# A change to a kernel

A Trainium2 kernel in raw Bass. Each change is traced through the code before it is run; then its result is given, and at the end why.

## The inputs

From the reference program:

~~~python
kernel_name = 'mk_seq_preln_d1_jaxref_r4_9e2440'
~~~

The reference program's inputs, by name, type and shape:

~~~text
L0_attn_x: float32 [2, 1024, 512]
L0_attn_wq: float32 [512, 512]
L0_attn_wk: float32 [512, 128]
L0_attn_wv: float32 [512, 128]
L0_attn_wo: float32 [512, 512]
L0_ffn_gate_W_packed: int32 [4096, 256]
L0_ffn_gate_scales: float32 [4096, 16]
L0_ffn_up_W_packed: int32 [4096, 256]
L0_ffn_up_scales: float32 [4096, 16]
L0_ffn_down_W_packed: int32 [512, 2048]
L0_ffn_down_scales: float32 [512, 128]
~~~

## The kernel

This version passes the check below. Parts that the changes do not touch are left out, as marked.

~~~python
from contextlib import ExitStack
import concourse.bass as bass
import numpy as np
from concourse import mybir
F32 = mybir.dt.float32
F32R = mybir.dt.float32r
BF16 = mybir.dt.bfloat16
FP8 = mybir.dt.float8e5
I32 = mybir.dt.int32
U32 = mybir.dt.uint32
ALU = mybir.AluOpType
ACT = mybir.ActivationFunctionType
AX_X = mybir.AxisListType.X
P = 128
B, T, D = 2, 1024, 512
HEADS, KV_HEADS, HD = 16, 4, 32
REP = HEADS // KV_HEADS
KV = KV_HEADS * HD
MLP, QBLOCK = 4096, 32
TILES = B * T // P
QT_TILES = T // P
DC = D // P
BANK = 512
EPS = 1e-5
MASKED = -1e30
VW = 2 * HD + 1
GELU_C, GELU_A = 0.7978845608028654, 0.044715
GROUP = 2 * P
GROUPS = MLP // GROUP
CHUNKS = B * T // BANK
WORDS = D // 2 * GROUP // P
CODE_SCALE = float(2 ** 14)
class Slots:
    def __init__(self, count, period, first, lag, lead=0):
        self.count, self.period, self.first, self.lag, self.lead = count, period, first, lag, lead
    def run(self, eng, emit):
        loops = (self.count - self.first) // self.period
        for j in range(-self.lead, self.first):
            emit(0, j)
        with eng.Fori(0, loops) as k:
            for j in range(self.first, self.first + self.period):
                emit(k, j)
        for j in range(self.first, self.count + self.lag - loops * self.period):
            emit(loops, j)
    def live(self, k, j):
        return not isinstance(k, int) or 0 <= self.period * k + j < self.count
def wait(eng, sem, value):
    if not isinstance(value, int) or value > 0:
        eng.wait_ge(sem, value)
def block_kernel(nc, x_in, wq_in, wk_in, wv_in, wo_in, rope_in, codes_in, scales_in, out):
    with ExitStack() as ctx:
        def sem(name):
            return ctx.enter_context(nc.semaphore(name))
        def in_scope(scope):
            return lambda name, cols, dt=F32: scope.enter_context(nc.sbuf_tensor(name, [P, cols], dt))
        sb = in_scope(ctx)
        x_res = sb("x_res", TILES * D)
        ident = sb("ident", P)
        ident_r = sb("ident_r", P, F32R)
# ... lines 60 to 70 left out
        neg_part = [sb(f"neg_part{r}", REP * 2) for r in range(2)]
        neg_max = sb("neg_max", REP)
        max_parts = [sb(f"max_parts{r}", REP * 2, F32R) for r in range(4)]
        inv_sum = [sb(f"inv_sum{r}", REP) for r in range(2)]
        with ExitStack() as scope_c:
            sb = in_scope(scope_c)
            q_nat = sb("q_nat", KV_HEADS * TILES * P)
# ... lines 78 to 80 left out
            with ExitStack() as scope_ab:
                sb = in_scope(scope_ab)
                v_parts = sb("v_parts", KV_HEADS * TILES * VW, F32R)
                k_stack = sb("k_stack", KV_HEADS * TILES * P, F32R)
                with ExitStack() as scope_a:
                    sb = in_scope(scope_a)
                    W = D + 2 * KV
# ... lines 88 to 96 left out
                k_blocks = sb("k_blocks", T, F32R)
                v_blocks = sb("v_blocks", QT_TILES * VW, F32R)
                probs = [sb(f"probs{r}", BANK) for r in range(4)]
                probs_hi = [sb(f"probs_hi{r}", BANK, F32R) for r in range(4)]
                probs_lo = [sb(f"probs_lo{r}", BANK, F32R) for r in range(4)]
                out_t = [sb(f"out_t{r}", BANK) for r in range(2)]
                part_hi = [sb(f"part_hi{r}", P) for r in range(2)]
                part_lo = [sb(f"part_lo{r}", P) for r in range(2)]
                q_parts = [sb(f"q_parts{r}", REP * 4 * HD, F32R) for r in range(2)]
                q_stack = [sb(f"q_stack{r}", REP * P, F32R) for r in range(QT_TILES)]
            with ExitStack() as scope_d:
                sb = in_scope(scope_d)
                xt_hi = sb("xt_hi", DC * B * T, F32R)
                xt_lo = sb("xt_lo", DC * B * T, F32R)
                wg_hi, wg_lo = [None, None], [None, None]
# ... lines 112 to 118 left out
        sb = in_scope(ctx)
# ... lines 120 to 124 left out
        psum = ctx.enter_context(nc.psum_tensor("psum", [P, 8 * BANK], F32))
        def bank(n, cols=BANK, at=0):
            return psum[:, n * BANK + at:n * BANK + at + cols]
        x_in_dma = [sem("x_in_dma0"), sem("x_in_dma1")]
        w_dma, rope_dma, wo_dma = sem("w_dma"), sem("rope_dma"), sem("wo_dma")
        consts = sem("consts")
# ... lines 131 to 136 left out
        b_q_hi, b_q_parts, b_qt_ps, b_qt_sb = sem("b_q_hi"), sem("b_q_parts"), sem("b_qt_ps"), sem("b_qt_sb")
        b_by_query, b_part_max, b_max, b_max_hi, b_max_parts, b_mt_ps, b_mt_sb = (sem("b_" + n) for n in (
            "by_query", "part_max", "max", "max_hi", "max_parts", "mt_ps", "mt_sb"))
        b_by_key, b_exp, b_pv = sem("b_by_key"), sem("b_exp"), sem("b_pv")
        b_hi = [sem("b_hi_even"), sem("b_hi_odd")]
        b_lo = [sem("b_lo_even"), sem("b_lo_odd")]
        b_k_dma, b_v_dma = ([sem(f"b_{n}_dma{half}") for half in range(2)] for n in "kv")
        b_out_sb, b_out_ps, b_inv, b_scaled, b_out = (sem("b_" + n) for n in (
            "out_sb", "out_ps", "inv", "scaled", "out"))
        c_attn, c_at_ps, c_at_hi, c_at_lo, c_proj, c_x, c_stats, c_mean, c_veps, c_rstd, c_xn, c_xt_ps, c_xt_hi, \
            c_xt_lo = (sem("c_" + n) for n in ("attn", "at_ps", "at_hi", "at_lo", "proj", "x", "stats", "mean",
                                               "veps", "rstd", "xn", "xt_ps", "xt_hi", "xt_lo"))
        codes_dma, scales_dma = sem("codes_dma"), sem("scales_dma")
# ... lines 150 to 153 left out
        out_dma = sem("out_dma")
        waits_of_pool, waits_of_dve = sem("waits_of_pool"), sem("waits_of_dve")
        passed = {}
        def wait_apart(eng, sem, value):
            wait(eng, sem, value)
            if not isinstance(value, int):
                eng.sem_inc(passed[eng.engine])
        def f32(ap):
            return ap.bitcast(F32)
        def by_g(ap, cols):
            return ap.rearrange("p (g c) -> p g c", g=KV_HEADS, c=cols)
        w_raw = q_nat[:, 0:DC * W]
        wo_raw = [t[:] for t in (*xn, *attn)]
        A = Slots(TILES, period=4, first=6, lag=4)
        def v_part(t, part):
            return by_g(v_parts[:], TILES * VW)[:, :, bass.ds(t * VW + part * HD, HD)]
        def x_tile(t):
            return x_res[:, bass.ds(t * D, D)]
        PAIR_CHUNKS = QT_TILES * (QT_TILES + 1) // 2
        UNITS = KV_HEADS * B * QT_TILES
        BS = Slots(KV_HEADS * B * PAIR_CHUNKS, period=PAIR_CHUNKS, first=10, lag=8, lead=25)
        LEAD_PARTS, LEAD_QUERIES, LEAD_QUERIES_SB = 24, 22, 21
        LEAD_BY_QUERY, LEAD_MAXIMA, LEAD_MAXIMA_SB = 14, 5, 4
        assert (LEAD_QUERIES - LEAD_MAXIMA) % PAIR_CHUNKS not in {
            (a * (a + 1) - b * (b + 1)) // 2 % PAIR_CHUNKS for a in range(QT_TILES) for b in range(QT_TILES)}
        FIRST_CHUNK = [i * (i + 1) // 2 for i in range(QT_TILES + 1)]
        def chunk(k, j):
            c = j % PAIR_CHUNKS
            i = max(i for i in range(QT_TILES) if FIRST_CHUNK[i] <= c)
            pair = k + j // PAIR_CHUNKS
            return pair, i, c - FIRST_CHUNK[i], QT_TILES * pair + i, PAIR_CHUNKS * k + j
        def unit_at(k, j):
            if not BS.live(k, j):
                return None
            pair, i, kb, u, _ = chunk(k, j)
            return (pair, i, u) if kb == 0 else None
        def units_before(k, j):
            if isinstance(k, int):
                j = min(j, PAIR_CHUNKS * (UNITS // QT_TILES - k))
                if PAIR_CHUNKS * k + j <= 0:
                    return 0
            return chunk(k, j - 1)[3] + 1
        def n_parts(i):
            return -(-(i + 1) * P // BANK)
        def pieces_of(i):
            out = []
            for c in range(n_parts(i)):
                keys = min((i + 1) * P - c * BANK, BANK)
                heads = min(REP, BANK // keys)
                out += [(range(h, h + heads), c, c * BANK, keys) for h in range(0, REP, heads)]
            return out
        PIECES_BEFORE = [sum(len(pieces_of(a)) for a in range(i)) for i in range(QT_TILES + 1)]
        def wo_part(k, j):
            return j + 8 if isinstance(k, int) and k == 0 and -8 <= j < DC - 8 else None
        def pieces_at(k, j):
            if not BS.live(k, j):
                return None, [], False
            pair, i, kb, u, _ = chunk(k, j)
            p = [(PIECES_BEFORE[-1] * pair + n, n % 2, *rest) for n, rest in enumerate(pieces_of(i), PIECES_BEFORE[i])]
            return (pair, i, u), p[len(p) * kb // (i + 1):len(p) * (kb + 1) // (i + 1)], kb == i
        C = Slots(TILES, period=2, first=6, lag=4)
        GROUP_ITEMS = CHUNKS * 2
        DS = Slots(GROUPS * GROUP_ITEMS, period=2 * GROUP_ITEMS, first=GROUP_ITEMS, lag=2)
        PIECE_AT = {2: 0, 4: 1, 6: 2}
        def piece(k, j):
            if j % GROUP_ITEMS in PIECE_AT and DS.live(k, j + GROUP_ITEMS):
                m = PIECE_AT[j % GROUP_ITEMS]
                g = j // GROUP_ITEMS + 1
                return m, g % 2, 6 * k + 3 * g + m
            return None
        def columns(buf, m):
            return buf[:, m * 2 * WORDS:(m + 1) * 2 * WORDS]
        CONSTS_A = 15
        def half_count(k, j):
            return PAIR_CHUNKS // 2 * k + j // 2 + 1
        block = ctx.enter_context(nc.Block())
        @block.sync
        def _(sp):
# ... lines 232 to 239 left out
            for c in range(DC):
                sp.dma_start(wo_raw[c], wo_in[c * P:(c + 1) * P, :]).then_inc(wo_dma, 16)
            sp.wait_ge(b_out, KV_HEADS * TILES)
            sp.wait_ge(wo_lo_done, DC)
            def load_group(g):
                sp.dma_start(codes[:], codes_in[bass.ds(g, 1), :, :].rearrange("g p w -> (g p) w")
                             ).then_inc(codes_dma, 16)
                sp.dma_start(scales[:], scales_in[bass.ds(g, 1), :, :].rearrange("g s w -> (g s) w").unsqueeze(1)
                             .broadcast_to([P // 16, 16, 3 * WORDS])).then_inc(scales_dma, 16)
# ... lines 249 to 259 left out
        def _(pool):
            passed[pool.engine] = waits_of_pool
            pool.memset(minus_half[:], -0.5).then_inc(consts, 1)
            pool.memset(ident[:], 0.0).then_inc(consts, 1)
            pool.memset(ident_bf[:], 0.0).then_inc(consts, 1)
            pool.memset(causal[:], 0.0).then_inc(consts, 1)
            pool.memset(causal_t[:], 0.0).then_inc(consts, 1)
            for r in range(2):
                first = by_g(k_parts[r][:], P)[:, :, 0:HD]
                pool.memset(f32(first), 0.0).then_inc(consts, 1)
            pool.wait_ge(consts, 7)
            for r in range(2):
                pool.memset(f32(by_g(k_parts[r][:], P)[:, :, 0:2]), 1.0).then_inc(consts, 1)
            v_ones = v_parts[:].rearrange("p (b c) -> p b c", c=VW)[:, :, VW - 1:VW]
            pool.memset(f32(v_ones), 1.0).then_inc(consts, 1)
            for m in (ident[:], ident_bf[:]):
                pool.affine_select(out=m, in_=m, compare_op=ALU.not_equal, fill=1.0, base=0,
                                   pattern=[[-1, P]], channel_multiplier=1).then_inc(consts, 1)
            pool.affine_select(out=causal[:], in_=causal[:], compare_op=ALU.is_ge, fill=MASKED, base=0,
                               pattern=[[-1, P]], channel_multiplier=1).then_inc(consts, 1)
            causal_t3 = causal_t[:].rearrange("p (h q) -> p h q", h=REP)
            pool.affine_select(out=causal_t3, in_=causal_t3, compare_op=ALU.is_ge, fill=MASKED, base=0,
                               pattern=[[0, REP], [1, P]], channel_multiplier=-1).then_inc(consts, 1)
            pool.wait_ge(consts, CONSTS_A - 1)
            pool.tensor_copy(ident_r[:], ident[:]).then_inc(consts, 1)
            def inverse_deviation(t, r, mean_sem, veps_sem, rstd_sem):
                wait_apart(pool, mean_sem, t + 1)
                pool.tensor_scalar(var_eps[:, r:r + 1], mean_var[:, 2 * r + 1:2 * r + 2], EPS, None,
                                   ALU.add).then_inc(veps_sem, 1)
                pool.wait_ge(veps_sem, t + 1)
                pool.tensor_tensor(rstd[:, r:r + 1], var_eps[:, r:r + 1], minus_half[:],
                                   ALU.pow).then_inc(rstd_sem, 1)
            def slot_a(k, j):
# ... lines 293 to 295 left out
                if A.live(k, j - 3):
# ... lines 297 to 314 left out
                    twice = k_nat[r][:].rearrange("p (g d) -> p g d", d=HD).unsqueeze(2).broadcast_to(
                        [P, KV_HEADS, 2, HD])
                    pool.tensor_copy(slots[:, :, 1:3, :], twice).then_inc(a_k_hi, 1)
                    pool.wait_ge(a_k_hi, t + 1)
                    pool.tensor_tensor(slots[:, :, 3, :], k_in, f32(slots[:, :, 1, :]),
                                       ALU.subtract).then_inc(a_k_parts, 1)
            A.run(pool, slot_a)
            pool.wait_ge(a_kt_sb, TILES)
            for r in range(2):
                pool.memset(f32(q_parts[r][:].rearrange("p (h c) -> p h c", h=REP)[:, :, 0:HD]), 0.0).then_inc(consts, 1)
            pool.wait_ge(consts, CONSTS_A + 2)
            def query_parts(pair, i, u):
                wait_apart(pool, b_qt_ps, u - 1)
                slots = q_parts[i % 2][:].rearrange("p (h s d) -> p h s d", h=REP, s=4)
                q_in = q_nat[:, bass.ds(u * P, P)].rearrange("p (h d) -> p h d", h=REP)
                pool.tensor_copy(slots[:, :, 1::2, :], q_in.unsqueeze(2).broadcast_to([P, REP, 2, HD])
                                 ).then_inc(b_q_hi, 1)
                wait_apart(pool, b_q_hi, u + 1)
                pool.tensor_tensor(slots[:, :, 2, :], q_in, f32(slots[:, :, 1, :]),
                                   ALU.subtract).then_inc(b_q_parts, 1)
            def load_blocks(pair, half):
                for dst, src, cols, done in ((k_blocks, k_stack, P, b_k_dma), (v_blocks, v_parts, VW, b_v_dma)):
                    n = QT_TILES // 2 * cols
                    pool.dma_start(dst[:, half * n:(half + 1) * n],
                                   src[:, bass.ds((2 * pair + half) * n, n)]).then_inc(done[half], 16)
            pool.wait_ge(a_rope, TILES)
            for half in range(2):
                load_blocks(0, half)
            def slot_b(k, j):
                if unit := unit_at(k, j + LEAD_PARTS):
                    query_parts(*unit)
                if BS.live(k, j - 1) and j % 2 == 1:
                    r = (j - 1) % 4
                    n = PAIR_CHUNKS * k + j - 1
                    pool.wait_ge(b_hi[0], half_count(k, j - 1))
                    pool.tensor_tensor(probs_lo[r][:], probs[r][:], f32(probs_hi[r][:]),
                                       ALU.subtract).then_inc(b_lo[0], 1)
                if BS.live(k, j - 4) and BS.live(k, j - 4 + PAIR_CHUNKS):
                    pair, i, kb, u, n = chunk(k, j - 4)
                    half = kb // (QT_TILES // 2)
                    if i == QT_TILES - 1 and kb % (QT_TILES // 2) == QT_TILES // 2 - 1:
                        pool.wait_ge(b_pv, n + 1)
                        load_blocks(pair + 1, half)
                if BS.live(k, j - 8):
                    pair, i, kb, u, n = chunk(k, j - 8)
                    if kb == i:
                        wait_apart(pool, b_scaled, u + 1)
                        pool.tensor_tensor(q_nat[:, bass.ds(u * P, P)], part_hi[i % 2][:], part_lo[i % 2][:],
                                           ALU.add).then_inc(b_out, 1)
            BS.run(pool, slot_b)
            pool.wait_ge(b_out, KV_HEADS * TILES)
            def weights_low(m, buf, n):
                pool.wait_ge(d_w_hi, n + 1)
                pool.tensor_tensor(columns(wg_lo[buf], m), w_full[:], f32(columns(wg_hi[buf], m)),
                                   ALU.subtract).then_inc(d_w_lo, 1)
            for m in range(3):
                weights_low(m, 0, m)
            def slot_c(k, j):
                t = 2 * k + j
                if C.live(k, j):
                    wait_apart(pool, c_at_ps, t - 1)
                    pool.tensor_copy(by_g(attn[j % 2][:], P),
                                     q_nat[:].rearrange("p (g c) -> p g c", g=KV_HEADS)[:, :, bass.ds(t * P, P)]
                                     ).then_inc(c_attn, 1)
                if C.live(k, j - 2):
                    inverse_deviation(t - 2, j % 2, c_mean, c_veps, c_rstd)
            C.run(pool, slot_c)
            def slot_d(k, j):
                s = DS.period * k + j
                if p := piece(k, j):
                    weights_low(*p)
                if DS.live(k, j):
                    pool.wait_ge(d_y_hi, s + 1)
                    pool.tensor_tensor(act_lo[j % 4][:], y_buf[j % 2][:], f32(act_hi[j % 4][:]),
                                       ALU.subtract).then_inc(d_y_lo, 1)
            DS.run(pool, slot_d)
        @block.scalar
        def _(act):
            w3 = w_raw.rearrange("p (c n) -> p c n", c=DC)
            for src, at, n in ((wq_in, 0, D), (wk_in, D, KV), (wv_in, D + KV, KV)):
                act.dma_start(w3[:, :, at:at + n], src.rearrange("(c p) n -> p c n", p=P)).then_inc(w_dma, 16)
            for b in range(B):
                act.dma_start(rope[:].rearrange("p (b n c) -> p b n c", b=B, n=QT_TILES)[:, b],
# ... lines 398 to 419 left out
            A.run(act, slot_a)
            def queries_out(pair, i, u):
                act.wait_ge(b_qt_ps, u + 1)
                act.activation(q_stack[i][:], bank(5), ACT.Copy).then_inc(b_qt_sb, 1)
            def maxima_out(pair, i, u):
                act.wait_ge(b_mt_ps, u + 1)
                act.activation(q_stack[i][0:2, :], psum[0:2, 5 * BANK:6 * BANK], ACT.Copy).then_inc(b_mt_sb, 1)
            def slot_b(k, j):
                if (c := wo_part(k, j)) is not None:
                    act.wait_ge(wo_dma, 16 * DC)
                    act.activation(wo_hi[:, c * D:(c + 1) * D], wo_raw[c], ACT.Copy).then_inc(wo_hi_done, 1)
                if unit := unit_at(k, j + LEAD_MAXIMA_SB):
                    maxima_out(*unit)
                if unit := unit_at(k, j + LEAD_QUERIES_SB):
                    queries_out(*unit)
                if BS.live(k, j):
                    pair, i, kb, u, n = chunk(k, j)
                    act.wait_ge(b_by_key, n + 1)
                    wait(act, b_pv, n - 3)
                    act.activation(probs[j % 4][:], bank(2 + j % 2), ACT.Exp).then_inc(b_exp, 1)
                    if j % 2 == 0:
                        act.wait_ge(b_exp, n + 1)
                        act.activation(probs_hi[j % 4][:], probs[j % 4][:], ACT.Copy).then_inc(b_hi[0], 1)
                if BS.live(k, j - 4):
                    pair, i, kb, u, n = chunk(k, j - 4)
                    if kb == i:
                        act.wait_ge(b_pv, n + 1)
                        wait(act, b_out_ps, u - 1)
                        act.activation(out_t[i % 2][0:VW, :], bank(4 + 3 * (i % 2))[0:VW, :],
                                       ACT.Copy).then_inc(b_out_sb, 1)
            BS.run(act, slot_b)
            def weights_high(m, buf, n):
                act.wait_ge(d_w, n + 1)
                act.activation(columns(wg_hi[buf], m), w_full[:], ACT.Copy).then_inc(d_w_hi, 1)
            for m in range(3):
                weights_high(m, 0, m)
            def slot_c(k, j):
                t = 2 * k + j
                if C.live(k, j - 1):
                    r = (j - 1) % 2
                    act.wait_ge(c_at_ps, t)
                    wait(act, c_proj, t - 2)
                    act.activation(lhs_hi[r][:], bank(r), ACT.Copy).then_inc(c_at_hi, 1)
                if C.live(k, j - 4):
                    act.wait_ge(c_xt_ps, t - 3)
                    act.activation(xt_hi[:].rearrange("p (c t) -> p c t", c=DC)[:, :, bass.ds((t - 4) * P, P)],
                                   bank(4 + j % 2).rearrange("p (c t) -> p c t", c=DC),
                                   ACT.Copy).then_inc(c_xt_hi, 1)
            C.run(act, slot_c)
            def slot_d(k, j):
# ... lines 470 to 477 left out
                if p := piece(k, j):
                    wait(act, d_down, DS.period * k + j // GROUP_ITEMS * GROUP_ITEMS)
                    weights_high(*p)
                if DS.live(k, j):
# ... lines 482 to 486 left out
        def _(dve):
            passed[dve.engine] = waits_of_dve
            def moments(t, r, r4, stats_sem, mean_sem):
                st = stats[:, 6 * r:6 * r + 6]
                dve.bn_stats(st, x_tile(t)).then_inc(stats_sem, 1)
                wait_apart(dve, stats_sem, t + 1)
                dve.bn_aggr(mean_var[:, 2 * r4:2 * r4 + 2], st).then_inc(mean_sem, 1)
            def normalise(t, r, r4, xn_sem):
                dve.tensor_scalar(xn[r][:], x_tile(t), mean_var[:, 2 * r4:2 * r4 + 1], rstd[:, r4:r4 + 1],
                                  ALU.subtract, ALU.mult).then_inc(xn_sem, 1)
            def slot_a(k, j):
# ... lines 498 to 509 left out
                if A.live(k, j - 3):
# ... lines 511 to 515 left out
                    for i, (at, n) in enumerate(((0, HEADS), (D, KV_HEADS))):
                        for which, dst in enumerate((by_cos[r], by_sin[r])):
                            table = rope[:, bass.ds((t - 3) * 4 * HD + (2 * i + which) * HD, HD)]
                            last = dve.tensor_tensor(
                                dst[:, at:at + n * HD].rearrange("p (h d) -> p h d", d=HD),
                                qk_raw[r][:, at:at + n * HD].rearrange("p (h d) -> p h d", d=HD),
                                table.unsqueeze(1).broadcast_to([P, n, HD]), ALU.mult)
                    last.then_inc(a_rope, 1)
                if A.live(k, j - 1):
                    r = (j - 1) % 2
                    dve.wait_ge(a_xt_hi, t)
                    dve.tensor_tensor(lhs_lo[r][:], bank(r), f32(lhs_hi[r][:]), ALU.subtract).then_inc(a_xt_lo, 1)
            A.run(dve, slot_a)
            def row_maxima(unit, its_pieces, last):
                pair, i, u = unit
                for n, r, heads, c, at, keys in its_pieces:
                    dve.wait_ge(b_by_query, n + 1)
                    dve.tensor_reduce(
                        neg_part[i % 2][:].rearrange("p (h c) -> p h c", h=REP)[:, heads.start:heads.stop, c],
                        bank(r, len(heads) * keys).rearrange("p (h k) -> p h k", h=len(heads)), axis=AX_X,
                        op=ALU.max, negate=True).then_inc(b_part_max, 1)
                if last:
                    dve.wait_ge(b_part_max, its_pieces[-1][0] + 1)
                    each = neg_part[i % 2][:].rearrange("p (h c) -> p h c", h=REP)[:, :, 0:n_parts(i)]
                    dve.tensor_reduce(neg_max[:], each, axis=AX_X, op=ALU.min).then_inc(b_max, 1)
                    dve.wait_ge(b_max, u + 1)
                    wait(dve, b_mt_ps, u - 3)
                    both = max_parts[i % 4][:].rearrange("p (h s) -> p h s", h=REP)
                    dve.tensor_copy(both[:, :, 0], neg_max[:]).then_inc(b_max_hi, 1)
                    dve.wait_ge(b_max_hi, u + 1)
                    dve.tensor_tensor(both[:, :, 1], neg_max[:], f32(both[:, :, 0]),
                                      ALU.subtract).then_inc(b_max_parts, 1)
            def slot_b(k, j):
                if (c := wo_part(k, j)) is not None:
                    part = slice(c * D, (c + 1) * D)
                    dve.wait_ge(wo_hi_done, c + 1)
                    dve.tensor_tensor(wo_lo[:, part], wo_raw[c], f32(wo_hi[:, part]),
                                      ALU.subtract).then_inc(wo_lo_done, 1)
                unit, its_pieces, last = pieces_at(k, j + LEAD_BY_QUERY)
                if unit:
                    row_maxima(unit, its_pieces, last)
                if BS.live(k, j - 1) and j % 2 == 0:
                    r = (j - 1) % 4
                    dve.wait_ge(b_exp, PAIR_CHUNKS * k + j)
                    dve.tensor_copy(probs_hi[r][:], probs[r][:]).then_inc(b_hi[1], 1)
                    dve.wait_ge(b_hi[1], half_count(k, j - 1))
                    dve.tensor_tensor(probs_lo[r][:], probs[r][:], f32(probs_hi[r][:]),
                                      ALU.subtract).then_inc(b_lo[1], 1)
                if BS.live(k, j - 7):
                    pair, i, kb, u, n = chunk(k, j - 7)
                    if kb == i:
                        out3 = bank(6, REP * VW).rearrange("p (h c) -> p h c", h=REP)
                        inv = inv_sum[i % 2]
                        dve.wait_ge(b_out_ps, u + 1)
                        dve.reciprocal(inv[:], out3[:, :, VW - 1]).then_inc(b_inv, 1)
                        dve.wait_ge(b_inv, u + 1)
                        wait(dve, b_out, u - 1)
                        inv3 = inv[:].unsqueeze(2).broadcast_to([P, REP, HD])
                        for dst, at in ((part_hi, 0), (part_lo, HD)):
                            last = dve.tensor_tensor(dst[i % 2][:].rearrange("p (h d) -> p h d", h=REP),
                                                     out3[:, :, at:at + HD], inv3, ALU.mult)
                        last.then_inc(b_scaled, 1)
            BS.run(dve, slot_b)
            def unpack(m, n, group_count):
                if m == 0:
                    dve.wait_ge(codes_dma, group_count)
# ... lines 582 to 597 left out
                for nibble in range(2):
                    last = dve.scalar_tensor_tensor(w_full[:, nibble * WORDS:(nibble + 1) * WORDS],
                                                    value[:, 2 * nibble, :], CODE_SCALE,
                                                    scales[:, m * WORDS:(m + 1) * WORDS], ALU.mult, ALU.mult)
                last.then_inc(d_w, 1)
            for m in range(3):
                unpack(m, m, 16)
# ... lines 605 to 649 left out
        def _(pe):
            pe.wait_ge(consts, CONSTS_A)
            pe.wait_ge(w_lo_done, 1)
            def split_product(dst, lhs, rhs, first=True, last=True, n=DC):
                for c in range(n):
                    for q, (a, b) in enumerate(((0, 0), (0, 1), (1, 0))):
                        mm = pe.matmul(dst, lhs(a, c), rhs(b, c), start=first and c == 0 and q == 0,
                                       stop=last and c == n - 1 and q == 2)
                return mm
            def slot_a(k, j):
                t = A.period * k + j
                if A.live(k, j - 1):
# ... lines 662 to 664 left out
                    for c in range(DC):
                        tr = pe.transpose(bank(r, P, c * P), xn[r][:, c * P:(c + 1) * P], ident[:])
                    tr.then_inc(a_xt_ps, 1)
                if A.live(k, j - 2):
                    r = j % 2
# ... lines 670 to 673 left out
                    for dst, at, n in ((bank(2 + 2 * r), 0, D), (bank(3 + 2 * r, 2 * KV), D, 2 * KV)):
                        mm = split_product(
                            dst, lambda a, c: (lhs_hi, lhs_lo)[a][r][:, c * P:(c + 1) * P],
                            lambda b, c: (w_hi, w_lo)[b][:, c * W + at:c * W + at + n])
                    mm.then_inc(a_qkv_ps, 1)
                if A.live(k, j - 4):
                    r = j % 2
                    pe.wait_ge(a_k_parts, t - 3)
                    wait(pe, a_kt_sb, t - 5)
                    for g in range(KV_HEADS):
                        tr = pe.transpose(bank(6 + r, P, g * P), f32(k_parts[r][:, g * P:(g + 1) * P]), ident[:])
                    tr.then_inc(a_kt_ps, 1)
            A.run(pe, slot_a)
            pe.wait_ge(a_kt_sb, TILES)
            def queries(pair, i, u, maxima_before):
                pe.wait_ge(b_q_parts, u + 1)
                wait(pe, b_qt_sb, u)
                wait(pe, b_mt_sb, maxima_before)
                for h in range(REP):
                    tr = pe.transpose(bank(5, P, h * P), f32(q_parts[i % 2][:, h * P:(h + 1) * P]), ident[:])
                tr.then_inc(b_qt_ps, 1)
            def maxima(pair, i, u, queries_before):
                pe.wait_ge(b_max_parts, u + 1)
                wait(pe, b_qt_sb, queries_before)
                wait(pe, b_mt_sb, u)
                for h in range(REP):
                    tr = pe.matmul(psum[0:2, 5 * BANK + h * P:5 * BANK + (h + 1) * P],
                                   max_parts[i % 4][:, 2 * h:2 * h + 2], ident_r[:], start=True, stop=True)
                tr.then_inc(b_mt_ps, 1)
            def scores_by_query(unit, its_pieces):
                pair, i, u = unit
                for n, r, heads, c, at, keys in its_pieces:
                    pe.wait_ge(b_qt_sb, u + 1)
                    wait(pe, b_part_max, n - 1)
                    diagonal = at + keys == (i + 1) * P
                    for place, h in enumerate(heads):
                        mm = pe.matmul(bank(r, keys, place * keys), q_stack[i][:, h * P:(h + 1) * P],
                                       k_stack[:, bass.ds(pair * T + at, keys)], start=True, stop=not diagonal)
                        if diagonal:
                            mm = pe.matmul(bank(r, P, (place + 1) * keys - P), ident_bf[:], causal[:],
                                           start=False, stop=True)
                    mm.then_inc(b_by_query, 1)
            def slot_b(k, j):
                if unit := unit_at(k, j + LEAD_MAXIMA):
                    maxima(*unit, units_before(k, j + LEAD_QUERIES))
                if unit := unit_at(k, j + LEAD_QUERIES):
                    queries(*unit, units_before(k, j + LEAD_MAXIMA))
                if BS.live(k, j):
                    pair, i, kb, u, n = chunk(k, j)
                    if kb == 0:
                        pe.wait_ge(b_mt_sb, u + 1)
                    if kb == i:
                        pe.wait_ge(b_k_dma[kb // (QT_TILES // 2)], 16 * (pair + 1))
                    wait(pe, b_exp, n - 1)
                    mm = pe.matmul(bank(2 + j % 2), k_blocks[:, kb * P:(kb + 1) * P], q_stack[i][:],
                                   start=True, stop=kb != i)
                    if kb == i:
                        mm = pe.matmul(bank(2 + j % 2), ident_bf[:], causal_t[:], start=False, stop=True)
                    mm.then_inc(b_by_key, 1)
                unit, its_pieces, _ = pieces_at(k, j + LEAD_BY_QUERY)
                if unit:
                    scores_by_query(unit, its_pieces)
                if BS.live(k, j - 3):
                    pair, i, kb, u, n = chunk(k, j - 3)
                    if kb == 0:
                        wait(pe, b_out_sb, u - 1)
                    if kb == i:
                        pe.wait_ge(b_v_dma[kb // (QT_TILES // 2)], 16 * (pair + 1))
                    r = (j - 3) % 4
                    pe.wait_ge(b_lo[r % 2], half_count(k, j - 3))
                    for q, part in enumerate((probs_hi, probs_lo)):
                        mm = pe.matmul(bank(4 + 3 * (i % 2))[0:VW, :], v_blocks[:, kb * VW:(kb + 1) * VW], part[r][:],
                                       start=kb == 0 and q == 0, stop=kb == i and q == 1)
                    mm.then_inc(b_pv, 1)
                if BS.live(k, j - 6):
                    pair, i, kb, u, n = chunk(k, j - 6)
                    if kb == i:
                        pe.wait_ge(b_out_sb, u + 1)
                        wait(pe, b_scaled, u)
                        for h in range(REP):
                            tr = pe.transpose(bank(6, VW, h * VW), out_t[i % 2][0:VW, h * P:(h + 1) * P],
                                              ident[0:VW, 0:VW])
                        tr.then_inc(b_out_ps, 1)
            BS.run(pe, slot_b)
            pe.wait_ge(wo_lo_done, DC)
            pe.wait_ge(b_out, KV_HEADS * TILES)
            def slot_c(k, j):
                t = 2 * k + j
                if C.live(k, j - 1):
# ... lines 763 to 765 left out
                    for c in range(DC):
                        tr = pe.transpose(bank(r, P, c * P), attn[r][:, c * P:(c + 1) * P], ident[:])
                    tr.then_inc(c_at_ps, 1)
                if C.live(k, j - 2):
                    r = j % 2
# ... lines 771 to 773 left out
                    mm = split_product(bank(2 + r), lambda a, c: (lhs_hi, lhs_lo)[a][r][:, c * P:(c + 1) * P],
                                       lambda b, c: (wo_hi, wo_lo)[b][:, c * D:(c + 1) * D])
                    mm.then_inc(c_proj, 1)
                if C.live(k, j - 4):
                    r = j % 2
                    pe.wait_ge(c_xn, t - 3)
                    wait(pe, c_xt_lo, t - 5)
                    for c in range(DC):
                        half, parity = c // 2, c % 2
                        tr = pe.transpose(bank(4 + r, P, c * P),
                                          xn[r][:, half * 2 * P + parity:(half + 1) * 2 * P:2], ident[:])
                    tr.then_inc(c_xt_ps, 1)
            C.run(pe, slot_c)
            pe.wait_ge(c_xt_lo, TILES)
            def slot_d(k, j):
                s = DS.period * k + j
                if DS.live(k, j):
                    g, chunk, half = j // GROUP_ITEMS, j // 2 % CHUNKS, j % 2
                    wait(pe, d_y, s - 1)
                    for m, done in ((0, d_gate), (1, d_up)):
                        if j % GROUP_ITEMS == 0:
                            pe.wait_ge(d_w_lo, 6 * k + 3 * g + m + 1)
                        split_product(
# ... lines 797 to 800 left out
                            lambda b, c: (xt_hi, xt_lo)[b][:, c * B * T + chunk * BANK:
                                                           c * B * T + (chunk + 1) * BANK]).then_inc(done, 1)
                if DS.live(k, j - 2):
                    i = j - 2
# ... lines 805 to 818 left out
def rope_tables():
    freqs = (1.0 / np.float32(10000.0) ** (np.arange(0, HD, 2, dtype=np.float32) / np.float32(HD))).astype(np.float32)
    angle = np.arange(T, dtype=np.float32)[:, None] * freqs[None, :]
    cos, sin = np.cos(angle), np.sin(angle)
    q = np.concatenate([cos, cos, sin, -sin], axis=1)
    return np.concatenate([q, q / np.float32(np.sqrt(HD))], axis=1).astype(np.float32)
def kernel(**inputs):
# ... lines 826 to 828 left out
    pair, blocks = P, GROUP // QBLOCK
# ... lines 830 to 844 left out
    args = [nc.dram_tensor(f"in_{n}", v.shape, mybir.dt.from_np(v.dtype), kind="ExternalInput").ap()
            for n, v in arrays.items()]
    out = nc.dram_tensor("out", (B * T, D), F32, kind="ExternalOutput").ap()
# ... lines 848 to 851 left out
~~~

## The check

Each version is built for the chip and then run in the instruction-level simulator with its race detector on. The run must end, and the outputs must be finite and agree with the reference within bounds. A version can fail by a data race, a semaphore race, a deadlock, NaN or inf, wrong values, a read of memory that it has not written, or a refusal by the build. The simulator fills memory that was never written with NaN and refuses most reads of bytes that still belong to an earlier tile.

## Change 1, to the kernel above

~~~diff
--- before.py
+++ after.py
@@ -102,7 +102,7 @@
                 out_t = [sb(f"out_t{r}", BANK) for r in range(2)]
                 part_hi = [sb(f"part_hi{r}", P) for r in range(2)]
                 part_lo = [sb(f"part_lo{r}", P) for r in range(2)]
-                q_parts = [sb(f"q_parts{r}", REP * 4 * HD, F32R) for r in range(2)]
+                q_parts = [sb(f"q_parts{r}", REP * 4 * HD, F32R) for r in range(4)]
                 q_stack = [sb(f"q_stack{r}", REP * P, F32R) for r in range(QT_TILES)]
             with ExitStack() as scope_d:
                 sb = in_scope(scope_d)
@@ -140,7 +140,7 @@
         b_by_key, b_exp, b_pv = sem("b_by_key"), sem("b_exp"), sem("b_pv")
         b_hi = [sem("b_hi_even"), sem("b_hi_odd")]
         b_lo = [sem("b_lo_even"), sem("b_lo_odd")]
-        b_k_dma, b_v_dma = ([sem(f"b_{n}_dma{half}") for half in range(2)] for n in "kv")
+        b_k_dma, b_v_dma = ([sem(f"b_{n}_dma{group}") for group in range(3)] for n in "kv")
         b_out_sb, b_out_ps, b_inv, b_scaled, b_out = (sem("b_" + n) for n in (
             "out_sb", "out_ps", "inv", "scaled", "out"))
         c_attn, c_at_ps, c_at_hi, c_at_lo, c_proj, c_x, c_stats, c_mean, c_veps, c_rstd, c_xn, c_xt_ps, c_xt_hi, \
@@ -169,19 +169,20 @@
             return by_g(v_parts[:], TILES * VW)[:, :, bass.ds(t * VW + part * HD, HD)]
         def x_tile(t):
             return x_res[:, bass.ds(t * D, D)]
+        ORDER = (0, 7, 1, 6, 2, 5, 3, 4)
+        PLACE = [ORDER.index(i) for i in range(QT_TILES)]
+        FIRST_CHUNK = [sum(i + 1 for i in ORDER[:place]) for place in range(QT_TILES)]
+        BLOCK_GROUPS = ((0, 2), (2, 5), (5, 8))
+        GROUP_OF = {first: group for group, (first, _) in enumerate(BLOCK_GROUPS)}
         PAIR_CHUNKS = QT_TILES * (QT_TILES + 1) // 2
         UNITS = KV_HEADS * B * QT_TILES
-        BS = Slots(KV_HEADS * B * PAIR_CHUNKS, period=PAIR_CHUNKS, first=10, lag=8, lead=25)
-        LEAD_PARTS, LEAD_QUERIES, LEAD_QUERIES_SB = 24, 22, 21
-        LEAD_BY_QUERY, LEAD_MAXIMA, LEAD_MAXIMA_SB = 14, 5, 4
-        assert (LEAD_QUERIES - LEAD_MAXIMA) % PAIR_CHUNKS not in {
-            (a * (a + 1) - b * (b + 1)) // 2 % PAIR_CHUNKS for a in range(QT_TILES) for b in range(QT_TILES)}
-        FIRST_CHUNK = [i * (i + 1) // 2 for i in range(QT_TILES + 1)]
+        BS = Slots(KV_HEADS * B * PAIR_CHUNKS, period=PAIR_CHUNKS, first=8, lag=8, lead=28)
+        LEAD_PARTS, LEAD_QUERIES, LEAD_BY_QUERY, LEAD_MAXIMA = 26, 21, 15, 5
         def chunk(k, j):
             c = j % PAIR_CHUNKS
-            i = max(i for i in range(QT_TILES) if FIRST_CHUNK[i] <= c)
+            place = max(n for n in range(QT_TILES) if FIRST_CHUNK[n] <= c)
             pair = k + j // PAIR_CHUNKS
-            return pair, i, c - FIRST_CHUNK[i], QT_TILES * pair + i, PAIR_CHUNKS * k + j
+            return pair, ORDER[place], c - FIRST_CHUNK[place], QT_TILES * pair + place, PAIR_CHUNKS * k + j
         def unit_at(k, j):
             if not BS.live(k, j):
                 return None
@@ -202,14 +203,15 @@
                 heads = min(REP, BANK // keys)
                 out += [(range(h, h + heads), c, c * BANK, keys) for h in range(0, REP, heads)]
             return out
-        PIECES_BEFORE = [sum(len(pieces_of(a)) for a in range(i)) for i in range(QT_TILES + 1)]
+        PIECES_BEFORE = [sum(len(pieces_of(i)) for i in ORDER[:place]) for place in range(QT_TILES + 1)]
         def wo_part(k, j):
             return j + 8 if isinstance(k, int) and k == 0 and -8 <= j < DC - 8 else None
         def pieces_at(k, j):
             if not BS.live(k, j):
                 return None, [], False
             pair, i, kb, u, _ = chunk(k, j)
-            p = [(PIECES_BEFORE[-1] * pair + n, n % 2, *rest) for n, rest in enumerate(pieces_of(i), PIECES_BEFORE[i])]
+            p = [(PIECES_BEFORE[-1] * pair + n, n % 2, *rest) for n, rest in enumerate(
+                pieces_of(i), PIECES_BEFORE[PLACE[i]])]
             return (pair, i, u), p[len(p) * kb // (i + 1):len(p) * (kb + 1) // (i + 1)], kb == i
         C = Slots(TILES, period=2, first=6, lag=4)
         GROUP_ITEMS = CHUNKS * 2
@@ -320,26 +322,36 @@
                                        ALU.subtract).then_inc(a_k_parts, 1)
             A.run(pool, slot_a)
             pool.wait_ge(a_kt_sb, TILES)
-            for r in range(2):
+            for r in range(4):
                 pool.memset(f32(q_parts[r][:].rearrange("p (h c) -> p h c", h=REP)[:, :, 0:HD]), 0.0).then_inc(consts, 1)
-            pool.wait_ge(consts, CONSTS_A + 2)
+            pool.wait_ge(consts, CONSTS_A + 4)
             def query_parts(pair, i, u):
-                wait_apart(pool, b_qt_ps, u - 1)
-                slots = q_parts[i % 2][:].rearrange("p (h s d) -> p h s d", h=REP, s=4)
-                q_in = q_nat[:, bass.ds(u * P, P)].rearrange("p (h d) -> p h d", h=REP)
+                wait_apart(pool, b_qt_ps, u - 3)
+                slots = q_parts[PLACE[i] % 4][:].rearrange("p (h s d) -> p h s d", h=REP, s=4)
+                q_in = q_nat[:, bass.ds((QT_TILES * pair + i) * P, P)].rearrange("p (h d) -> p h d", h=REP)
                 pool.tensor_copy(slots[:, :, 1::2, :], q_in.unsqueeze(2).broadcast_to([P, REP, 2, HD])
                                  ).then_inc(b_q_hi, 1)
                 wait_apart(pool, b_q_hi, u + 1)
                 pool.tensor_tensor(slots[:, :, 2, :], q_in, f32(slots[:, :, 1, :]),
                                    ALU.subtract).then_inc(b_q_parts, 1)
-            def load_blocks(pair, half):
-                for dst, src, cols, done in ((k_blocks, k_stack, P, b_k_dma), (v_blocks, v_parts, VW, b_v_dma)):
-                    n = QT_TILES // 2 * cols
-                    pool.dma_start(dst[:, half * n:(half + 1) * n],
-                                   src[:, bass.ds((2 * pair + half) * n, n)]).then_inc(done[half], 16)
+            def load_blocks(pair, dst, src, cols, group, done):
+                first, end = BLOCK_GROUPS[group]
+                pool.dma_start(dst[:, first * cols:end * cols],
+                               src[:, bass.ds((QT_TILES * pair + first) * cols, (end - first) * cols)]
+                               ).then_inc(done[group], 16)
             pool.wait_ge(a_rope, TILES)
-            for half in range(2):
-                load_blocks(0, half)
+            for group in range(3):
+                load_blocks(0, k_blocks, k_stack, P, group, b_k_dma)
+                load_blocks(0, v_blocks, v_parts, VW, group, b_v_dma)
+            def reload(k, j, lag, used, dst, src, cols, done):
+                if not (BS.live(k, j - lag) and BS.live(k, j - lag + PAIR_CHUNKS)):
+                    return
+                pair, i, kb, u, n = chunk(k, j - lag)
+                for group, (first, end) in enumerate(BLOCK_GROUPS):
+                    last_user = [tile for tile in ORDER if tile >= end - 1][-1]
+                    if (i, kb) == (last_user, end - 1):
+                        pool.wait_ge(used, n + 1)
+                        load_blocks(pair + 1, dst, src, cols, group, done)
             def slot_b(k, j):
                 if unit := unit_at(k, j + LEAD_PARTS):
                     query_parts(*unit)
@@ -349,17 +361,13 @@
                     pool.wait_ge(b_hi[0], half_count(k, j - 1))
                     pool.tensor_tensor(probs_lo[r][:], probs[r][:], f32(probs_hi[r][:]),
                                        ALU.subtract).then_inc(b_lo[0], 1)
-                if BS.live(k, j - 4) and BS.live(k, j - 4 + PAIR_CHUNKS):
-                    pair, i, kb, u, n = chunk(k, j - 4)
-                    half = kb // (QT_TILES // 2)
-                    if i == QT_TILES - 1 and kb % (QT_TILES // 2) == QT_TILES // 2 - 1:
-                        pool.wait_ge(b_pv, n + 1)
-                        load_blocks(pair + 1, half)
+                reload(k, j, 2, b_by_key, k_blocks, k_stack, P, b_k_dma)
+                reload(k, j, 5, b_pv, v_blocks, v_parts, VW, b_v_dma)
                 if BS.live(k, j - 8):
                     pair, i, kb, u, n = chunk(k, j - 8)
                     if kb == i:
                         wait_apart(pool, b_scaled, u + 1)
-                        pool.tensor_tensor(q_nat[:, bass.ds(u * P, P)], part_hi[i % 2][:], part_lo[i % 2][:],
+                        pool.tensor_tensor(q_nat[:, bass.ds((QT_TILES * pair + i) * P, P)], part_hi[PLACE[i] % 2][:], part_lo[PLACE[i] % 2][:],
                                            ALU.add).then_inc(b_out, 1)
             BS.run(pool, slot_b)
             pool.wait_ge(b_out, KV_HEADS * TILES)
@@ -428,10 +436,6 @@
                 if (c := wo_part(k, j)) is not None:
                     act.wait_ge(wo_dma, 16 * DC)
                     act.activation(wo_hi[:, c * D:(c + 1) * D], wo_raw[c], ACT.Copy).then_inc(wo_hi_done, 1)
-                if unit := unit_at(k, j + LEAD_MAXIMA_SB):
-                    maxima_out(*unit)
-                if unit := unit_at(k, j + LEAD_QUERIES_SB):
-                    queries_out(*unit)
                 if BS.live(k, j):
                     pair, i, kb, u, n = chunk(k, j)
                     act.wait_ge(b_by_key, n + 1)
@@ -440,12 +444,16 @@
                     if j % 2 == 0:
                         act.wait_ge(b_exp, n + 1)
                         act.activation(probs_hi[j % 4][:], probs[j % 4][:], ACT.Copy).then_inc(b_hi[0], 1)
+                if unit := unit_at(k, j + LEAD_MAXIMA):
+                    maxima_out(*unit)
+                if unit := unit_at(k, j + LEAD_QUERIES):
+                    queries_out(*unit)
                 if BS.live(k, j - 4):
                     pair, i, kb, u, n = chunk(k, j - 4)
                     if kb == i:
                         act.wait_ge(b_pv, n + 1)
                         wait(act, b_out_ps, u - 1)
-                        act.activation(out_t[i % 2][0:VW, :], bank(4 + 3 * (i % 2))[0:VW, :],
+                        act.activation(out_t[PLACE[i] % 2][0:VW, :], bank(4 + 3 * (PLACE[i] % 2))[0:VW, :],
                                        ACT.Copy).then_inc(b_out_sb, 1)
             BS.run(act, slot_b)
             def weights_high(m, buf, n):
@@ -531,16 +539,16 @@
                 for n, r, heads, c, at, keys in its_pieces:
                     dve.wait_ge(b_by_query, n + 1)
                     dve.tensor_reduce(
-                        neg_part[i % 2][:].rearrange("p (h c) -> p h c", h=REP)[:, heads.start:heads.stop, c],
+                        neg_part[PLACE[i] % 2][:].rearrange("p (h c) -> p h c", h=REP)[:, heads.start:heads.stop, c],
                         bank(r, len(heads) * keys).rearrange("p (h k) -> p h k", h=len(heads)), axis=AX_X,
                         op=ALU.max, negate=True).then_inc(b_part_max, 1)
                 if last:
                     dve.wait_ge(b_part_max, its_pieces[-1][0] + 1)
-                    each = neg_part[i % 2][:].rearrange("p (h c) -> p h c", h=REP)[:, :, 0:n_parts(i)]
+                    each = neg_part[PLACE[i] % 2][:].rearrange("p (h c) -> p h c", h=REP)[:, :, 0:n_parts(i)]
                     dve.tensor_reduce(neg_max[:], each, axis=AX_X, op=ALU.min).then_inc(b_max, 1)
                     dve.wait_ge(b_max, u + 1)
                     wait(dve, b_mt_ps, u - 3)
-                    both = max_parts[i % 4][:].rearrange("p (h s) -> p h s", h=REP)
+                    both = max_parts[PLACE[i] % 4][:].rearrange("p (h s) -> p h s", h=REP)
                     dve.tensor_copy(both[:, :, 0], neg_max[:]).then_inc(b_max_hi, 1)
                     dve.wait_ge(b_max_hi, u + 1)
                     dve.tensor_tensor(both[:, :, 1], neg_max[:], f32(both[:, :, 0]),
@@ -565,14 +573,14 @@
                     pair, i, kb, u, n = chunk(k, j - 7)
                     if kb == i:
                         out3 = bank(6, REP * VW).rearrange("p (h c) -> p h c", h=REP)
-                        inv = inv_sum[i % 2]
+                        inv = inv_sum[PLACE[i] % 2]
                         dve.wait_ge(b_out_ps, u + 1)
                         dve.reciprocal(inv[:], out3[:, :, VW - 1]).then_inc(b_inv, 1)
                         dve.wait_ge(b_inv, u + 1)
                         wait(dve, b_out, u - 1)
                         inv3 = inv[:].unsqueeze(2).broadcast_to([P, REP, HD])
                         for dst, at in ((part_hi, 0), (part_lo, HD)):
-                            last = dve.tensor_tensor(dst[i % 2][:].rearrange("p (h d) -> p h d", h=REP),
+                            last = dve.tensor_tensor(dst[PLACE[i] % 2][:].rearrange("p (h d) -> p h d", h=REP),
                                                      out3[:, :, at:at + HD], inv3, ALU.mult)
                         last.then_inc(b_scaled, 1)
             BS.run(dve, slot_b)
@@ -690,7 +698,7 @@
                 wait(pe, b_qt_sb, u)
                 wait(pe, b_mt_sb, maxima_before)
                 for h in range(REP):
-                    tr = pe.transpose(bank(5, P, h * P), f32(q_parts[i % 2][:, h * P:(h + 1) * P]), ident[:])
+                    tr = pe.transpose(bank(5, P, h * P), f32(q_parts[PLACE[i] % 4][:, h * P:(h + 1) * P]), ident[:])
                 tr.then_inc(b_qt_ps, 1)
             def maxima(pair, i, u, queries_before):
                 pe.wait_ge(b_max_parts, u + 1)
@@ -698,7 +706,7 @@
                 wait(pe, b_mt_sb, u)
                 for h in range(REP):
                     tr = pe.matmul(psum[0:2, 5 * BANK + h * P:5 * BANK + (h + 1) * P],
-                                   max_parts[i % 4][:, 2 * h:2 * h + 2], ident_r[:], start=True, stop=True)
+                                   max_parts[PLACE[i] % 4][:, 2 * h:2 * h + 2], ident_r[:], start=True, stop=True)
                 tr.then_inc(b_mt_ps, 1)
             def scores_by_query(unit, its_pieces):
                 pair, i, u = unit
@@ -714,16 +722,12 @@
                                            start=False, stop=True)
                     mm.then_inc(b_by_query, 1)
             def slot_b(k, j):
-                if unit := unit_at(k, j + LEAD_MAXIMA):
-                    maxima(*unit, units_before(k, j + LEAD_QUERIES))
-                if unit := unit_at(k, j + LEAD_QUERIES):
-                    queries(*unit, units_before(k, j + LEAD_MAXIMA))
                 if BS.live(k, j):
                     pair, i, kb, u, n = chunk(k, j)
                     if kb == 0:
                         pe.wait_ge(b_mt_sb, u + 1)
-                    if kb == i:
-                        pe.wait_ge(b_k_dma[kb // (QT_TILES // 2)], 16 * (pair + 1))
+                    if kb in GROUP_OF and PLACE[i] < 2:
+                        pe.wait_ge(b_k_dma[GROUP_OF[kb]], 16 * (pair + 1))
                     wait(pe, b_exp, n - 1)
                     mm = pe.matmul(bank(2 + j % 2), k_blocks[:, kb * P:(kb + 1) * P], q_stack[i][:],
                                    start=True, stop=kb != i)
@@ -733,16 +737,20 @@
                 unit, its_pieces, _ = pieces_at(k, j + LEAD_BY_QUERY)
                 if unit:
                     scores_by_query(unit, its_pieces)
+                if unit := unit_at(k, j + LEAD_MAXIMA):
+                    maxima(*unit, units_before(k, j + LEAD_QUERIES))
+                if unit := unit_at(k, j + LEAD_QUERIES):
+                    queries(*unit, units_before(k, j + LEAD_MAXIMA + 1))
                 if BS.live(k, j - 3):
                     pair, i, kb, u, n = chunk(k, j - 3)
                     if kb == 0:
                         wait(pe, b_out_sb, u - 1)
-                    if kb == i:
-                        pe.wait_ge(b_v_dma[kb // (QT_TILES // 2)], 16 * (pair + 1))
+                    if kb in GROUP_OF and PLACE[i] < 2:
+                        pe.wait_ge(b_v_dma[GROUP_OF[kb]], 16 * (pair + 1))
                     r = (j - 3) % 4
                     pe.wait_ge(b_lo[r % 2], half_count(k, j - 3))
                     for q, part in enumerate((probs_hi, probs_lo)):
-                        mm = pe.matmul(bank(4 + 3 * (i % 2))[0:VW, :], v_blocks[:, kb * VW:(kb + 1) * VW], part[r][:],
+                        mm = pe.matmul(bank(4 + 3 * (PLACE[i] % 2))[0:VW, :], v_blocks[:, kb * VW:(kb + 1) * VW], part[r][:],
                                        start=kb == 0 and q == 0, stop=kb == i and q == 1)
                     mm.then_inc(b_pv, 1)
                 if BS.live(k, j - 6):
@@ -751,7 +759,7 @@
                         pe.wait_ge(b_out_sb, u + 1)
                         wait(pe, b_scaled, u)
                         for h in range(REP):
-                            tr = pe.transpose(bank(6, VW, h * VW), out_t[i % 2][0:VW, h * P:(h + 1) * P],
+                            tr = pe.transpose(bank(6, VW, h * VW), out_t[PLACE[i] % 2][0:VW, h * P:(h + 1) * P],
                                               ident[0:VW, 0:VW])
                         tr.then_inc(b_out_ps, 1)
             BS.run(pe, slot_b)
~~~

### Trace

1. Hunks, in order.
   - `q_parts` goes from 2 to 4 buffers.
   - `b_k_dma` and `b_v_dma` go from 2 to 3 semaphores each.
   - `ORDER`, `PLACE`, a new `FIRST_CHUNK`, `BLOCK_GROUPS` and `GROUP_OF` appear. `BS` takes first=8, lead=28, the leads become 26/21/15/5, and `chunk` follows `ORDER`.
   - `PIECES_BEFORE` and `pieces_at` go by place.
   - Pool: four memsets and a consts wait, `query_parts` slots and q_nat index, `load_blocks` per group, and `reload` for K at lag 2 and V at lag 5. The output index changes.
   - Act: maxima and queries copies move after the exp, and `out_t` and its bank go by place.
   - DVE: neg_part, max_parts, inv_sum and part_hi/lo go by place.
   - PE: buffers by place, DMA waits at `kb in GROUP_OF and PLACE[i] < 2`, and maxima/queries after the scores.

2. Tables. Units of length 1,8,2,7,3,6,4,5 give `FIRST_CHUNK` = 0,1,9,11,18,21,27,31, total 36. `u` is now 8*pair+place. q_nat is indexed by `QT_TILES * pair + i` in both `query_parts` and the output add, so each tile reads and writes its own columns. This closes.

3. Slots. loops = (288-8)//36 = 7. The prologue is j=-28..7, the loop j=8..43, the tail k=7, j=8..43. The largest look-ahead in the loop is 216+43+26 = 285 < 288, and the deepest look-back is j-8 = 0. No emission leaves the range. The even lead and period keep the j%2 and j%4 buffer choices.

4. q_parts. Reuse is four units apart, and `wait_apart(pool, b_qt_ps, u - 3)` means unit u-4 was transposed. Units u-4 and u start at least 14 chunks apart, so PE's queries at lead 21 come earlier in slots than Pool's lead 26. Memset count: 15+4 = `CONSTS_A + 4`. This closes. The growth is 2 x 512 x 4 = 4096 bytes per partition; the total cannot be formed from the printed lines.

5. Is bank 5 still safe with queries and maxima in one slot? Maxima waits `b_qt_sb` for `units_before(k, j + LEAD_QUERIES)`, the queries of earlier slots. Queries waits `b_mt_sb` for `units_before(k, j + LEAD_MAXIMA + 1)`, which includes this slot's maxima. Act copies maxima first, then queries, after the exp of chunk j, whose by-key matmul PE issued at the top of the slot. No cycle appears, and each write of the bank follows its copy-out.

6. q_stack[i]. Unit i of the next pair is copied 36-21 = 15 slots after its start in this pair, and a unit has at most 8 chunks. Act has by then passed `b_by_key` for those chunks. The maxima rows are written at s-5, while the last by-query piece is at s-15+i, at latest s-8. `b_max_parts` links them through DVE. This closes.

7. Pieces. Counts for i=0..7 are 1,2,4,4,5,6,8,8, total 38, which is even, so bank parity `n % 2` alternates across pairs. `wait(pe, b_part_max, n - 1)` still covers the bank two pieces back. max_parts: `wait(dve, b_mt_ps, u - 3)` covers unit u-4; for u=8 DVE is at slot 21 and maxima of unit 4 at slot 13. This closes.

8. First loads. Groups are blocks 0-1, 2-4 and 5-7. Tile 0 waits group 0 at kb=0; tile 7 waits groups 0, 1, 2 at kb=0, 2, 5 with 16*(pair+1). For pair 0 each block has a wait before its first read.

9. Do the reloads come after the last reader of every block in the group? `last_user = [tile for tile in ORDER if tile >= end - 1][-1]`.
   - Group 0, end=2: tiles >= 1, last is 4, trigger (4,1), chunk 32. Blocks 0 and 1 are last read at chunks 31 and 32. Good.
   - Group 1, end=5: tiles >= 4, last is 4, trigger (4,4), chunk 35. Blocks 2, 3, 4 are last read at chunks 33, 34, 35. Good.
   - Group 2, end=8: tiles >= 7, only tile 7, trigger (7,7), chunk 1+7 = 8. The group holds blocks 5 and 6 too. Tile 6 (chunks 11-17) reads block 5 at chunk 16 and block 6 at chunk 17. Tile 5 (chunks 21-26) reads block 5 at chunk 26. These readers come after the trigger.

10. Is anything holding the group 2 reload back? For k=0, j=10, Pool runs `reload(k, j, 2, b_by_key, ...)`: j-2 = 8, chunk gives (7,7), both `BS.live` calls are true, and `pool.wait_ge(used, n + 1)` asks for b_by_key >= 9. It then issues `load_blocks(pair + 1, ...)` into `k_blocks[:, 5*P:8*P]`. That orders the DMA only after chunks 0-8.

11. Is PE ordered after that DMA at chunk 16? The matmul reads `k_blocks[:, kb * P:(kb + 1) * P]` with kb=5, i=6. `PLACE[6]` is 3, so `PLACE[i] < 2` is false and no `b_k_dma` wait is issued. The next wait on `b_k_dma[2]` is tile 7 of pair 1 at chunk 36+1+5 = 42. Pool increments seen by PE in between (b_q_parts, b_lo[0]) mark Pool's compute, not the DMA's landing. The Trainium skill's DMA page says only the full completion semaphore shows that data has landed. The write and the read are therefore unordered in both directions.

12. V has the same fault: at j=13, `b_pv` >= 9 releases the load of v_blocks 5-7, while PV of chunks 16, 17 and 26 still reads blocks 5 and 6. If the DMA lands early, tiles 6 and 5 use the next (batch, head) pair's keys and values, giving wrong finite numbers as well.

13. Remaining places. Triggers at chunks 8, 32, 35 all fall in the loop with pair <= 6, so pair+1 <= 7 stays in bounds. In the tail `BS.live` at +36 is false. out_t, part_hi/lo and banks 4 and 7 alternate by place with waits `b_out_ps`, `b_out` and `b_out_sb` at u-1, which match two buffers. No deadlock is found there.

14. Weighing: the group 2 reload conflicts on every schedule, since no wait orders it against the reads at chunk 16, first in pair 0. The wrong values come from the same fault, but the race detector is expected to report the unordered DMA write and PE read first. The forecast is a data race on k_blocks.

Verdict before the run: it fails with a data race (chance of passing: 3 in 100).

### Result

The version failed with a data race.

~~~text
RaceCondition: Single-core race (core 0)
READ(k_blocks) without proper synchronization with prior op WRITE(k_blocks) that updates b_k_dma2 to 32, but this READ only waited on b_k_dma2 >= 16. The prior op is SDMA packets on SWDGE queue 0 (qPoolDynamic) engines 0,1,2,3,4,5,6,7,8,9,10,11,12,13,14,15 (#6 on engine 0).
Prior Instruction I-510 :  PL DMACopy out=[dt.float32r@k_blocks_set+640:[[1024, 128], [1, 384]]] in=[dt.float32r@k_stack_set:R[Pool_tmp_508][[8192, 128], [1, 384]]] queue=qPoolDynamic mode=Copy oob_is_err=True cce_op=AluOpType.bypass single_packet=False ant_dge_precooked=False  update:S[b_k_dma2]+=16
Current Instruction I-4973 :  PE Matmult wait:S[b_exp]>=R[PE_tmp_4970] out=[dt.float32@psum_set+1024:[[4096, 128], [1, 512]]] in=[dt.float32r@q_stack6_set:[[512, 128], [1, 512]], dt.float32r@k_blocks_set+640:[[1024, 128], [1, 128]]] start_tensor_calc=True stop_tensor_calc=True tile_size=(128, 128) tile_position=(0, 0)  update:S[b_by_key]++1
~~~

## Trying a fix

Steps 9 to 11 found this fault: I-510 reloads `k_blocks` columns 640 to 1023, group 2, and raises `b_k_dma2` to 32 while I-4973 reads block 5 for tile 6, having waited only for 16. `reload` must choose the last reader of any block in the group; V shares that line.

~~~diff
--- before.py
+++ after.py
@@ -349,6 +349,6 @@
                 pair, i, kb, u, n = chunk(k, j - lag)
                 for group, (first, end) in enumerate(BLOCK_GROUPS):
-                    last_user = [tile for tile in ORDER if tile >= end - 1][-1]
-                    if (i, kb) == (last_user, end - 1):
+                    last_user = [tile for tile in ORDER if tile >= first][-1]
+                    if (i, kb) == (last_user, min(last_user, end - 1)):
                         pool.wait_ge(used, n + 1)
                         load_blocks(pair + 1, dst, src, cols, group, done)
~~~

Group 2 now triggers at (5, 5), chunk 26, after block 7 at 8, block 6 at 17 and block 5 at 26. Groups 0 and 1 keep chunks 32 and 35. Pool slots 28 and 31 issue K and V in the loop, well before tile 7 of the next pair reads block 5 at chunk 42. DMA counts stay the same and no circular wait appears. The remaining risk is a fault past chunk 16 that the race hid. Chance of passing: 88 in 100.

The patched version passed the check.

The run confirms that the moved trigger passes, in the simulator only, as the patched version was not run on a chip. It cures the fault: K and V reloads of group 2 now follow their last readers. It gives up only the earlier start at chunk 8; three groups and the new order stay.

## Why change 1 failed

The rule comes from the code: a reload must follow the last reader of any block in its group, not only of the group's last block. Before the change, tiles rose to 7 and tile 7 came last, so its reads of blocks 3 and 7, followed by a `b_pv` wait, ended each half's use. A chip could be harmed: the next pair's keys and values would replace live ones.

The trace in hindsight. The forecast was right. Step 9 decided it, and steps 10 and 11 then reached the reported pair of operations, down to pair 0, block 5 and tile 6. The result settles the K race. The V twin in step 12 is not named by the message and was not run separately; it follows from the same `reload`, and the patched version moves its trigger to chunk 26 as well. Step 3 gives too weak a reason for the buffer choices: an even period keeps `j % 2`, but `j % 4` needs a period divisible by 4, which 36 is, and the lead plays no part. The finding rested on no left-out line.

To carry over. When a loop's visiting order changes and buffers are reloaded in groups, list the last reader of each block in a group, not just of its last block, and compare the latest with the reload's trigger; then check which readers actually wait on the reload's semaphore.
